# Sparse-edge index and placement arithmetic moved from GpSimd to ScalarE, with a re-based rule table, a DVE-computed degree factor, reordered GpSimd setup and a shifted first-hop step schedule

A Trainium2 kernel in raw Bass, reviewed for correctness before it was run.

## The reference

~~~python
import numpy as np
import jax
import jax.numpy as jnp
def _softmax(x, axis=-1):
    return jax.nn.softmax(x, axis=axis)
def _gelu(x):
    return jax.nn.gelu(x, approximate=True)
def _silu(x):
    return jax.nn.silu(x)
def _sigmoid(x):
    return jax.nn.sigmoid(x)
def _layernorm(x, axis=-1, eps=1e-05):
    m = jnp.mean(x, axis=axis, keepdims=True)
    v = jnp.var(x, axis=axis, keepdims=True)
    return (x - m) / jnp.sqrt(v + eps)
def _scatter_add(tgt, idx, src, axis=0):
    return tgt.at[idx].add(src)
def _segment_sum(src, seg, n):
    return jax.ops.segment_sum(src, seg, n)
kernel_name = 'mk_gnn_resnorm_d1_gnn_r32_c59dbb'
def setup_inputs(seed: int=0):
    np.random.seed(seed)
    _w = jnp.asarray
    def _rec_inputs():
        import jax
        import jax.numpy as jnp
        _gk = jax.random.key(seed)
        x = -0.0003713 + 1 * jax.random.normal(jax.random.fold_in(_gk, 1), (3125, 256), jnp.float32)
        src = jax.random.randint(jax.random.fold_in(_gk, 2), (50000,), 0, 3125, jnp.int32)
        dst = jax.random.randint(jax.random.fold_in(_gk, 3), (50000,), 0, 3125, jnp.int32)
        _o = jnp.argsort(dst, stable=True)
        src = src[_o]
        dst = dst[_o]
        edge_type_8 = jax.random.randint(jax.random.fold_in(_gk, 12), (50000,), 0, 8, jnp.int32)
        return (x, src, dst, edge_type_8)
    x, src, dst, edge_type_8 = _rec_inputs()
    def _L0_gnn_setup():
        import jax, jax.numpy as jnp
        import numpy as np
        N, E = (50000, 25000)
        IN = HID = OUT = 256
        K = 3
        def _gcn_norm(edge_index, num_nodes):
            row, col = (edge_index[0], edge_index[1])
            deg = jax.ops.segment_sum(jnp.ones((edge_index.shape[1],), jnp.float32), col, num_segments=num_nodes)
            dis = jnp.where(deg > 0, jax.lax.rsqrt(jnp.maximum(deg, 1.0)), 0.0)
            return dis[row] * dis[col]
        def _tagconv(x, src, dst, norm, W, b):
            out = x @ W[0]
            h = x
            for k in range(1, K + 1):
                msg = norm[:, None] * h[src]
                h = jax.ops.segment_sum(msg, dst, num_segments=x.shape[0])
                out = out + h @ W[k]
            return out + b
        key = jax.random.key(seed)
        ks = jax.random.split(key, 9)
        s = 0.02
        return {'x': jax.random.normal(ks[0], (N, IN), dtype=jnp.float32), 'edge_index': jax.random.randint(ks[1], (2, E), 0, N, dtype=jnp.int32), 'edge_type': jax.random.randint(ks[2], (E,), 0, 8, dtype=jnp.int32), 'W1': jax.random.normal(ks[3], (K + 1, IN, HID), dtype=jnp.float32) * s, 'b1': jnp.zeros((HID,), dtype=jnp.float32), 'W2': jax.random.normal(ks[4], (K + 1, HID, HID), dtype=jnp.float32) * s, 'b2': jnp.zeros((HID,), dtype=jnp.float32), 'W3': jax.random.normal(ks[5], (K + 1, HID, OUT), dtype=jnp.float32) * s, 'b3': jnp.zeros((OUT,), dtype=jnp.float32)}
    _L0_gnn_all = _L0_gnn_setup()
    _L0_gnn_in = {k: v for k, v in _L0_gnn_all.items() if k in ('W1', 'b1', 'W2', 'b2', 'W3', 'b3')}
    del _L0_gnn_all
    return {'x': x, 'src': src, 'dst': dst, 'edge_type_8': edge_type_8, 'L0_gnn_W1': _L0_gnn_in['W1'], 'L0_gnn_b1': _L0_gnn_in['b1'], 'L0_gnn_W2': _L0_gnn_in['W2'], 'L0_gnn_b2': _L0_gnn_in['b2'], 'L0_gnn_W3': _L0_gnn_in['W3'], 'L0_gnn_b3': _L0_gnn_in['b3']}
def reference(x, src, dst, edge_type_8, L0_gnn_W1, L0_gnn_b1, L0_gnn_W2, L0_gnn_b2, L0_gnn_W3, L0_gnn_b3):
    import jax
    import jax.numpy as jnp
    def _L0_gnn_ref(x, edge_index, edge_type, W1, b1, W2, b2, W3, b3):
        import jax, jax.numpy as jnp
        import numpy as np
        N, E = (50000, 25000)
        IN = HID = OUT = 256
        K = 3
        def _gcn_norm(edge_index, num_nodes):
            row, col = (edge_index[0], edge_index[1])
            deg = jax.ops.segment_sum(jnp.ones((edge_index.shape[1],), jnp.float32), col, num_segments=num_nodes)
            dis = jnp.where(deg > 0, jax.lax.rsqrt(jnp.maximum(deg, 1.0)), 0.0)
            return dis[row] * dis[col]
        def _tagconv(x, src, dst, norm, W, b):
            out = x @ W[0]
            h = x
            for k in range(1, K + 1):
                msg = norm[:, None] * h[src]
                h = jax.ops.segment_sum(msg, dst, num_segments=x.shape[0])
                out = out + h @ W[k]
            return out + b
        src, dst = (edge_index[0], edge_index[1])
        norm = _gcn_norm(edge_index, x.shape[0])
        h = jax.nn.relu(_tagconv(x, src, dst, norm, W1, b1))
        h = jax.nn.relu(_tagconv(h, src, dst, norm, W2, b2))
        return _tagconv(h, src, dst, norm, W3, b3)
    edge_index = jnp.stack([src, dst])
    x = _layernorm(x + _L0_gnn_ref(x, edge_index, edge_type_8, L0_gnn_W1, L0_gnn_b1, L0_gnn_W2, L0_gnn_b2, L0_gnn_W3, L0_gnn_b3), axis=-1)
    return x
_drawn_inputs = setup_inputs
def setup_inputs(seed=0):
    import zlib
    import numpy as np
    out = dict(_drawn_inputs(seed))
    spreads = {'L0_gnn_b1': (0.0, 0.544), 'L0_gnn_b2': (0.0, 0.1), 'L0_gnn_b3': (0.0, 0.1)}
    factors = {'L0_gnn_W1': 3.608}
    for name, (base, spread) in spreads.items():
        noise = np.random.default_rng([zlib.crc32(name.encode()), seed]).standard_normal(out[name].shape)
        drawn = base * np.exp(spread * noise) if base else spread * noise
        out[name] = jnp.asarray(drawn.astype(out[name].dtype))
    for name, factor in factors.items():
        out[name] = (out[name] * factor).astype(out[name].dtype)
    return out
~~~

## The kernel before

This version passed the check below.

Parts that the change does not touch are left out, as marked.

~~~python
from contextlib import ExitStack
import concourse.bass as bass
from concourse import mybir
P = 128
N = 3125
E = 50000
F = 256
NT = 25
NP = NT * P
TAIL = N - (NT - 1) * P
EVEN = TAIL // 16 * 16
WIN = 128
GRAN = 16
GD = 5
GS = 4
GW = GS * GD
TD = 19
ND = TD * P
DENSE = [*range(TD), NT - 1]
TAILAT = (NT - 1) * P
BH = GS * -(-ND // GW)
BT = TAILAT // GD
NTB = -(-N // GD) - BT
NW = BH + NTB
NG = -(-NW // GS)
NC = BH * GD
TC = TAILAT - BT * GD
NQ = 3
QW = 5
QK = -(-BH // P)
HALF = 64
GH = 32
GV = 5
PG = 2
PW = PG * GV
PF = PW - 1
NPAIR = -(-(N - ND) // (PG * GH))
NE = NPAIR * PW
NR = NE + NTB
NHOP = 2 * (NT - 1 - TD)
NGA = NHOP * PF
NST = GV * (NT - TD)
LONG = ((0, 2), (0, 0), (1, 0))
WG = WIN // GRAN
FULL = (GV - 1) * WG
NSLOT, NFIRST = 24, 16
SGW = 18
FIRST = {3: 2, 5: 5, 6: 7, 8: 10, 9: 15, 11: 17, 12: 20, 14: 22, 15: 25, 16: 27, 18: 30}
STEPS = {4: 5, 8: 10, 11: 15, 15: 20, 19: 25}
JZ = 1536
HP = 125
HN = N // HP
HV = HN + 1
KQ = 2
QB = 2 * QW + 1
MID = (GD - 1) / 2
VALID = MID * MID + 0.5
KEYS = NT * GD
BV = 8
NB = -(-NW // BV)
NO = 3
CST = 22
SPREAD = 17
RULED = 24
OUTSIDE = 4096.0
LONGER = {2: 5, 5: 10, 8: 15, 12: 20, 15: 25, 18: 30}
LAST = {4: 5, 8: 10, 11: 15, 15: 20, 18: 25}
LAG = 3
LATER = (0, 2, 5, 9, 10, 15)
AHEAD = 9
BEHIND_P = {6: (4, 5), 7: (6,)}
KEYED = {("V", 0, 3, 5): 0, ("V", 0, 3, 15): 1}
BEHIND_V = {3: (0, 1), 5: (2, 3), 6: (4, 5), 7: (6,), 19: (7,), 21: (8,), 23: (9,), 24: (10,)}
SECOND = 11
MARKS = {("V", 0, 3, 1): 3, ("V", 0, 3, 3): 5, ("V", 0, 3, 5): 7, ("V", 0, 3, 9): 9, ("V", 0, 3, 18): 11, ("V", 0, 3, 22): 13}
SPLITS = {("V", 0, 3, 8): 3, ("V", 0, 3, 11): 4, ("V", 0, 3, 14): 5}
PAIRED = (6, 6, 2, 2)
MID_D, MID_G, LEAD = 8, 14, 16
NW1 = 6
AQ = (0, 1, 2)
VL = 2
RB = 4
SC = 64.0
SV = 16.0
EPS = 1e-5
XC = (0, 4, 8, 12, 17, 21, 25)
SX = 64.0
SW = 1024.0
NCH = -(-E // P)
PT = 9
LOW = 2.0 ** -5
HIGH = 60000.0
AMAX = 87.5
NAM = 4 * NT
ALU = mybir.AluOpType
ACT = mybir.ActivationFunctionType
AX = mybir.AxisListType
# ... lines 98 to 179 left out
def general_path(nc, x, edges, Ws, bb, vd, out, A8, bank, cst, dg, w, g, lnb, identf, onesf, S, s_msg):
# ... lines 181 to 218 left out
    DG = bank[7]
# ... lines 220 to 405 left out
def bass_tag_gnn_layernorm(nc, x, xt, table, heads, edges, Ws, bs, vd, vh, out):
    SCHED = schedule()
# ... lines 408 to 428 left out
    RING = ring(SCHED)
    HOPS = [(L, k) for L in range(3) for k in (2, 1, 0)]
# ... lines 431 to 436 left out
    with ExitStack() as ctx:
        def sb(name, shape, dt):
            return ctx.enter_context(nc.sbuf_tensor(name, shape, dt))
        def ps(name, shape, dt):
            return ctx.enter_context(nc.psum_tensor(name, shape, dt))
        def sem(name):
            return ctx.enter_context(nc.semaphore(name))
        A8 = sb("A8", [P, NT, NC], F8)
        AT = sb("AT", [P, NT, TC + HALF], F16)
        V = [sb(f"V{i}", [P, NT, 512], F16) for i in range(2)]
        SG = sb("SG", [P, NE, GH], F8)
        KS = sb("KS", [P, NR], I32)
        KD = sb("KD", [P, NR], F16)
# ... lines 450 to 454 left out
        GB = sb("GB", [P, NSLOT, 512], F16)
# ... lines 456 to 485 left out
        OB = w1[:, 0:NO * P * BV].rearrange("p (r u j v) -> p r u j v", r=NO, u=BV // VL, v=VL)
        iotaB = w1[:, 3072:3072 + P * VL].rearrange("p (j v) -> p j v", v=VL)
        KKb = w1[:, 3328:3328 + QK * P]
        OK = g2[:, 0:NO * KEYS * BV].rearrange("p (r u j v) -> p r u j v", r=NO, u=BV // VL, v=VL)
# ... lines 490 to 494 left out
        OH = v0[0:HP, 6400:6400 + HV * HALF].rearrange("p (u j v) -> p u j v", u=U2, v=VL)
        OQ = v0[0:HP, 8192:8192 + HV * QB].rearrange("p (u j v) -> p u j v", u=U2, v=VL)
        OG = v0[0:HP, 8704:8704 + HV * 4 * NPAIR].rearrange("p (u j v) -> p u j v", u=U2, v=VL)
# ... lines 498 to 505 left out
        G = g1[:, 8960:8960 + 4 * P * (QW + 1)].bitcast(I32).rearrange("p (q s e) -> p q s e", q=QW + 1, s=2)
# ... lines 507 to 529 left out
        PB = [bank[bank_of[e]] for e in range(len(p_of))]
        def first_acc(t):
            at = F * (t % 2) if t < len(PAIRED) else 0
            return bank[bank_of[pe_no[(0, 3, t)]]][0:P if t < NT - 1 else HALF, at:at + F]
        def x_part(c, half):
            a, b = XC[c], XC[c + 1]
            return (gT[:, a:b, :, half, :], xT[:, F * a:F * b].rearrange("p (t c n) -> p t c n", c=2, n=P))
        TB = bank[3:5]
        CB = bank[3]
        BB = bank[5:7]
        names = ("s_h s_w s_b s_cst s_cnt s_idx s_wk s_ki s_kt s_kb s_ka s_hs s_oh s_up s_og s_gc s_vis s_ev "
                 "s_ob s_dw s_pl5 s_rl s_wq s_wi s_deg s_dg s_sq s_cs s_whi s_xh s_xd s_pj s_pm s_sm s_c0 s_c5 s_hs64 s_ps s_a1 s_d1 s_a2 "
                 "s_v s_g s_tp s_th s_tl s_z s_ln s_sd s_o s_dd s_st s_ck s_pk s_flag s_turn s_lp "
                 "s_ld s_pl s_at s_at0 s_sg s_dl s_pc s_yg s_yh s_yl s_ps5 s_cp5 s_k5 s_t5 s_s5 s_gm s_nr s_wl").split()
        S = {n: sem(n) for n in names}
        t2 = w[:, 2:4, :]
        s_xl = [sem(f"s_xl{i}") for i in range(RB)]
        s_xt = [sem(f"s_xt{i}") for i in range(2)]
        s_x = [sem(f"s_x{i}") for i in range(len(XC) - 1)]
        s_ol = [sem(f"s_ol{i}") for i in range(RB)]
        s_msg = [sem(f"s_msg{i}") for i in range(9 * NQ)]
        s_gl = [sem(f"s_gl{i}") for i in range(QW + 1)]
        s_vd = [sem(f"s_vd{i}") for i in range(2)]
        s_gb = [sem(f"s_gb{i}") for i in range(NSLOT)]
        split = [w[:, i, :].bitcast(F16).rearrange("p (c h m) -> p c h m", c=2, h=2) for i in range(2)]
        def landings(L, t):
# ... lines 556 to 576 left out
        def _(sp):
# ... lines 578 to 589 left out
            def flip(L, t):
                if by_queue(L, t):
                    n = n_of[(L - 1, 0, t)]
                    sp.wait_ge(S["s_yl"], x_no[(L, t)] + 1)
                    sp.dma_start_transpose(gT[:, t].rearrange("p c h m -> p (c h) m"),
                                           split[n % 2].rearrange("p c h m -> p (c h m)")).then_inc(s_xt[n % 2], 16)
            def fetch_w(m):
                i = m
# ... lines 598 to 619 left out
            for L in range(3):
                sp.dma_start(bb[:, L, :], bs[L].rearrange("(a n) -> a n", a=1).broadcast_to([P, F])).then_inc(S["s_b"], 16)
            sp.wait_ge(S["s_pc"], SPREAD)
            sp.dma_start(ruled, rules).then_inc(S["s_rl"], 16)
            sp.wait_ge(S["s_dw"], 2)
            for c in range(3, len(XC) - 1):
# ... lines 626 to 662 left out
        def _(pool):
            iota = dict(channel_multiplier=0, allow_small_or_imprecise_dtypes=True)
            pool.memset(ones16[:, :], 1.0).then_inc(S["s_cst"], 1)
            pool.iota(iotaB, pattern=[[1, P], [0, VL]], base=0, **iota).then_inc(S["s_cst"], 1)
            pool.iota(iotaQ, pattern=[[1, QB], [0, VL]], base=0, **iota).then_inc(S["s_cst"], 1)
            pool.memset(gb[0:HALF, 512:512 + 3 * P], 1.0).then_inc(S["s_cst"], 1)
            pool.wait_ge(S["s_cst"], 4)
            pool.affine_select(out=m_low, in_=m_low, compare_op=ALU.is_gt, fill=0.0, base=0,
                               pattern=[[1, P]], channel_multiplier=-1).then_inc(S["s_cst"], 1)
            pool.affine_select(out=m_from, in_=m_from, compare_op=ALU.is_ge, fill=0.0, base=0,
                               pattern=[[-1, P]], channel_multiplier=1).then_inc(S["s_cst"], 1)
            pool.affine_select(out=m_past, in_=m_past, compare_op=ALU.is_gt, fill=0.0, base=-HALF,
                               pattern=[[1, P]], channel_multiplier=-1).then_inc(S["s_cst"], 1)
            pool.wait_ge(S["s_cst"], 5)
            pool.affine_select(out=m_low, in_=m_low, compare_op=ALU.is_ge, fill=0.0, base=HALF,
                               pattern=[[-1, P]], channel_multiplier=1).then_inc(S["s_cst"], 1)
            for j, (step, first) in enumerate(((PG * GH, ND), (PG * GH, ND + PG * GH), (PG * GH, ND + GH),
                                               (GD, BT * GD))):
                pool.iota(iotaG[:, NPAIR * j:NPAIR * (j + 1), :], pattern=[[step, NPAIR], [0, VL]], base=first - JZ,
                          **iota).then_inc(S["s_cst"], 1)
            pool.iota(thr[:, 0, :], pattern=[[GD * P, QW]], base=0, channel_multiplier=GD,
                      allow_small_or_imprecise_dtypes=True).then_inc(S["s_cst"], 1)
            pool.memset(identf[:, :], 0.0).then_inc(S["s_cst"], 1)
            pool.wait_ge(S["s_cst"], 14)
            pool.tensor_scalar(thr[:, 1, :], thr[:, 0, :], MID, 0.0, ALU.add, ALU.add).then_inc(S["s_cst"], 1)
            pool.affine_select(out=identf[:, :], in_=identf[:, :], compare_op=ALU.not_equal, fill=1.0, base=0,
                               pattern=[[-1, P]], channel_multiplier=1).then_inc(S["s_cst"], 1)
            pool.iota(thS[:, :], pattern=[[-2, GD + 1]], base=GD, **iota).then_inc(S["s_cst"], 1)
            pool.memset(less[:, :], -1.0).then_inc(S["s_pc"], 1)
            pool.wait_ge(S["s_pc"], 1)
            pool.affine_select(out=less[:, :], in_=less[:, :], compare_op=ALU.is_ge, fill=-float(FULL), base=NPAIR - 1,
                               pattern=[[0, 1]], channel_multiplier=-1).then_inc(S["s_pc"], 1)
            pool.wait_ge(S["s_pc"], 2)
            pool.affine_select(out=less[:, :], in_=less[:, :], compare_op=ALU.is_ge, fill=-1.0, base=2 * NPAIR - 1,
                               pattern=[[0, 1]], channel_multiplier=-1).then_inc(S["s_pc"], 1)
            pool.memset(onesf[:, :], 1.0).then_inc(S["s_cst"], 1)
            pool.wait_ge(S["s_idx"], 1)
            for q in range(QW):
                pool.indirect_dma_start(G[:, q, :, :].rearrange("p s e -> p (s e)"), None, table[:, :],
                                        bass.IndirectOffsetOnAxis(ap=idx[:, q:q + 1], axis=0)).then_inc(s_gl[q], 16)
            pool.memset(mine, 0.0).then_inc(S["s_pc"], 1)
            pool.memset(rules, 0.0).then_inc(S["s_pc"], 1)
            pool.memset(places, 0.0).then_inc(S["s_pl5"], 1)
            pool.wait_ge(S["s_pl5"], 1)
            pool.affine_select(out=places, in_=places, compare_op=ALU.not_equal, fill=1.0, base=GD - 1,
                               pattern=[[-1, GD * P + GD - 1]], channel_multiplier=GD).then_inc(S["s_pl5"], 1)
            by = rules[:, :, 0:NE].rearrange("p d (u m) -> p d u m", m=PW)
            to = mine[:, :, 0:NE].rearrange("p j (u m) -> p j u m", m=PW)
            pool.wait_ge(S["s_pc"], 5)
            for d, a, b in ((0, 1, 1), (1, GRAN, -GRAN), (2, 1, -1), (7, -GRAN * FULL, -1)):
                pool.memset(by[:, d, :, GV - 1], float(a)).then_inc(S["s_pc"], 1)
                pool.memset(by[:, d, :, GV], float(b)).then_inc(S["s_pc"], 1)
            pool.iota(by[:, 6, :, 0:GV - 1], pattern=[[0, NPAIR], [WG, GV - 1]], base=0, **iota).then_inc(S["s_pc"], 1)
            pool.iota(by[:, 6, :, GV + 1:PW], pattern=[[0, NPAIR], [WG, GV - 1]], base=0, **iota).then_inc(S["s_pc"], 1)
            pool.iota(rules[:, 3, 0:NE].rearrange("p (g v) -> p g v", v=GV), pattern=[[GH, NE // GV], [0, GV]],
                      base=ND, **iota).then_inc(S["s_pc"], 1)
            pool.iota(rules[:, 3, NE:NR], pattern=[[GD, NTB]], base=BT * GD, **iota).then_inc(S["s_pc"], 1)
            def picked(z, j, n, width, value=1.0):
                pool.affine_select(out=z, in_=z, compare_op=ALU.not_equal, fill=value, base=-NPAIR * j,
                                   pattern=[[-1, n], [0, width]], channel_multiplier=1).then_inc(S["s_pc"], 1)
            picked(to[:, 0], 0, NPAIR, PW)
            picked(to[:, 1], 2, NPAIR, PW)
            picked(to[:, 2, :, 0:GV - 1], 0, NPAIR, GV - 1)
            picked(to[:, 2, :, GV + 1:PW], 1, NPAIR, GV - 1)
            picked(mine[:, 2, NE:NR].unsqueeze(2), 3, NTB, 1)
            picked(to[:, 3, :, GV - 1:GV], 0, NPAIR, 1, -float(GRAN))
            picked(to[:, 3, :, GV:GV + 1], 1, NPAIR, 1, float(GRAN))
            pool.iota(place, pattern=[[1, P]], base=0, **iota).then_inc(S["s_pc"], 1)
            for n, many in enumerate((float(E), 0.0, 17.0, float(E))):
                pool.memset(want[:, n:n + 1], many).then_inc(S["s_cst"], 1)
            steps5 = 0
            def done5(ins):
                nonlocal steps5
                steps5 += 1
                ins.then_inc(S["s_ps5"], 1)
                pool.wait_ge(S["s_ps5"], steps5)
            def factors():
                pool.wait_ge(S["s_dg"], 4)
                pool.wait_ge(S["s_c0"], 1)
                pool.tensor_scalar(cst[:, 1, :], cst[:, 0, :], SC, 0.0, ALU.mult, ALU.add).then_inc(S["s_cs"], 1)
                pool.tensor_scalar(cst[:, 7, :], dg[:, 7, :], 0.5 / SX, 0.0, ALU.mult, ALU.add).then_inc(S["s_sm"], 1)
                pool.tensor_scalar(cst[:, 3, :], dg[:, 5, :], 2.0 / SV, 0.0, ALU.mult, ALU.add).then_inc(S["s_cs"], 1)
                pool.tensor_scalar(cst[:, 4, :], dg[:, 5, :], 2.0 / (SV * SC), 0.0, ALU.mult,
                                   ALU.add).then_inc(S["s_cs"], 1)
                pool.memset(AT[:, :, TC + TAIL:TC + HALF], 0.0).then_inc(S["s_at0"], 1)
            def fetch_edges():
                pool.wait_ge(S["s_cp5"], 2)
                done5(pool.tensor_scalar(mid[:, 0:1], per[:, 4:5], float(FULL), per[:, 5:6], ALU.add, ALU.min))
                done5(pool.tensor_scalar(idx[0:NR, QW:QW + 1], mid[:, 0:1], per[:, 0:1], per[:, 6:7], ALU.mult,
                                         ALU.add))
                pool.indirect_dma_start(G[0:NR, QW, :, :].rearrange("p s e -> p (s e)"), None, table[:, :],
                                        bass.IndirectOffsetOnAxis(ap=idx[0:NR, QW:QW + 1], axis=0))\
                    .then_inc(s_gl[QW], 16)
            def place_edges():
                pool.wait_ge(S["s_pc"], RULED + 1)
                done5(pool.tensor_scalar(mid[:, 1:2], mid[:, 0:1], per[:, 1:2], per[:, 7:8], ALU.mult, ALU.add))
                done5(pool.tensor_scalar(place, place, per[:, 2:3], mid[:, 1:2], ALU.mult, ALU.add))
                done5(pool.tensor_scalar(place, place, -1.0, 0.0, ALU.max, ALU.min))
                done5(pool.tensor_scalar(place, place, OUTSIDE, per[:, 3:4], ALU.mult, ALU.subtract))
            def pass_edges():
                pool.wait_ge(S["s_ki"], 1)
                pool.wait_ge(s_gl[QW], 16)
                pool.tensor_copy(wf[0:NR, 0:P], G[0:NR, QW, 0, :]).then_inc(S["s_k5"], 1)
                done5(pool.tensor_copy(wf[0:NR, P:2 * P], G[0:NR, QW, 1, :]))
                pool.tensor_tensor(wf[0:NR, P:2 * P], wf[0:NR, P:2 * P], place, ALU.add).then_inc(S["s_k5"], 1)
            def enlarged(t):
                r = P if t < NT - 1 else HALF
                pool.wait_ge(S["s_a2"], t + 1)
                if t >= RB:
                    pool.wait_ge(S["s_v"], t - RB + 1)
                pool.tensor_scalar(t1[0:r, t % RB, :], V[0][0:r, t, 0:F], SC, 0.0, ALU.mult,
                                   ALU.add).then_inc(S["s_hs64"], 1)
            pool.wait_ge(S["s_dg"], 3)
            done5(pool.tensor_scalar(dg[:, 4, :], dg[:, 0, :], 1.0, 0.0, ALU.min, ALU.add))
            pool.tensor_tensor(cst[:, 0, :], dg[:, 3, :], dg[:, 4, :], ALU.mult).then_inc(S["s_c0"], 1)
            pool.wait_ge(S["s_kt"], 1)
            for t in range(RB):
                enlarged(t)
            factors()
            for t in range(RB, 6):
                enlarged(t)
            fetch_edges()
            for t in range(6, 9):
                enlarged(t)
            place_edges()
            for t in range(9, 12):
                enlarged(t)
            pass_edges()
            for t in range(12, NT):
                enlarged(t)
            pool.wait_ge(S["s_s5"], 2)
            for h, (L, k) in enumerate(HOPS):
                pool.wait_ge(s_vd[vbuf[(L, k + 1)]], 16 * (NT + 1) * (h // 2 + 1))
                was = None
                for st in (it[3] for it in SCHED if it[:3] == ("G", L, k)):
                    for d, p in fetches(st):
                        slot, _, before = RING[fetched(L, k) + d]
# ... lines 800 to 808 left out
        def _(act):
            act.wait_ge(S["s_cst"], 1)
            act.activation(lnb[:, 0, 0:1], ones16[:, 0:1], ACT.Sign)
            act.wait_ge(S["s_w"], 16)
            act.activation(Whl[:, 0, :, 3, 0:F], W3, ACT.Copy, scale=SW).then_inc(S["s_whi"], 1)
            def x_high(c):
                act.wait_ge(s_x[c], 16)
                if XC[c + 1] > 17:
                    act.wait_ge(S["s_ki"], QK // KQ)
                if XC[c + 1] > 21:
                    act.wait_ge(S["s_k5"], 2)
                high, xs = x_part(c, 0)
                act.activation(high, xs, ACT.Copy, scale=SX).then_inc(S["s_xh"], 1)
            def w_high(u, high, scratch):
                act.wait_ge(s_xl[u % RB], 16 * (u // RB + 1))
                act.activation(high, xr[:, u % RB, :], ACT.Copy, scale=SV).then_inc(S["s_wi"], 1)
                act.wait_ge(S["s_wi"], 2 * u + 1)
                if u >= 2:
                    act.wait_ge(S["s_wq"], u - 1)
                act.activation(scratch, high, ACT.Copy, scale=SC).then_inc(S["s_wi"], 1)
            def scale_start(k, t):
                act.wait_ge(S["s_pj"], s_no[(0, k, t)] + 1)
                acc = PB[pe_no[(0, k, t)]][:, 0:512 if t < NT - 1 else F]
                act.activation(acc, acc, ACT.Copy, scale=cst[:, 7, t:t + 1]).then_inc(S["s_pm"], 1)
            for c in range(3):
                x_high(c)
            for u in range(2):
                w_high(u, Whl[:, 0, u % 2, 2, 0:F], g[:, 2 + u % 2, :])
            act.wait_ge(S["s_cst"], 17)
            for q in AQ:
                act.wait_ge(S["s_dl"], q + 1)
                for i in range(GD + 1):
                    n = (q * (GD + 1) + i) * P
                    act.activation(v0[:, n:n + P], gf[:, q * P:(q + 1) * P], ACT.Sign, scale=2.0,
                                   bias=thS[:, i:i + 1], accum_out=cS[:, q, i:i + 1]).then_inc(S["s_sg"], 1)
            act.wait_ge(S["s_cst"], 18)
            act.activation(lnb[:, 1, 0:2], onesf[:, :], ACT.Sqrt)
            act.wait_ge(S["s_gc"], 1)
            act.wait_ge(S["s_pc"], 3)
            act.activation(found[:, :], bank[5][0:4 * NPAIR, 0:1], ACT.Relu, bias=less[:, :]).then_inc(S["s_cp5"], 1)
            act.wait_ge(S["s_dg"], 1)
            act.activation(dg[:, 2, :], dg[:, 1, :], ACT.Sqrt).then_inc(S["s_sq"], 1)
            def kept(c):
# ... lines 852 to 862 left out
            def last_rows(i):
                act.wait_ge(S["s_ev"], groups_of(i)[-1] + 1)
                if i == TD:
                    act.wait_ge(S["s_at0"], 1)
                    act.activation(AT[HALF:P, NT - 1, :], AT[0:HALF, NT - 1, :], ACT.Copy,
                                   scale=1.0 / SC).then_inc(S["s_at"], 1)
                    return
                act.activation(A8[HALF:P, NT - 1, i * P:(i + 1) * P], A8[0:HALF, NT - 1, i * P:(i + 1) * P], ACT.Copy,
                               scale=1.0 / SC, saturate=False).then_inc(S["s_at"], 1)
            def scaled(ms):
                act.wait_ge(S["s_nr"], turn(ms[0]) + 1)
                for m in ms:
                    ln = lnb[0:rows(order[(2, 0)][m]), spot(m), :]
                    y = g[0:rows(order[(2, 0)][m]), m % RB, :]
                    act.activation(y, y, ACT.Identity, scale=ln[:, 9:10], bias=ln[:, 10:11]).then_inc(S["s_o"], 1)
            was = None
            for it in trailing(SCHED, 0, 2):
                if was == ("V", 0, 3, 3):
                    act.wait_ge(S["s_gc"], 2)
                    act.activation(per[:, :], bank[7][0:NR, 0:8], ACT.Copy).then_inc(S["s_cp5"], 1)
                if KEYED.get(was) == 1:
                    kept(1)
                if was and was[:3] == ("V", 0, 3):
                    for gi in BEHIND_V.get(was[3], ()):
                        columns(gi)
                        if gi == groups_of(0)[-1]:
                            last_rows(0)
                if was == ("V", 0, 3, 3):
                    act.wait_ge(S["s_cs"], 4)
                    act.wait_ge(S["s_sm"], 1)
                    act.activation(cst[HALF:P, 7, NT - 1:NT], cst[0:HALF, 7, NT - 1:NT], ACT.Copy).then_inc(S["s_sm"], 1)
                    act.activation(cst[HALF:P, 4, NT - 1:NT], cst[0:HALF, 4, NT - 1:NT], ACT.Copy).then_inc(S["s_sm"], 1)
                if was in SPLITS:
                    x_high(SPLITS[was])
# ... lines 897 to 911 left out
                if it[0] == "T":
# ... lines 913 to 917 left out
                    act.activation(gT[:, t, :, 0, :], TB[j % 2][:, 0:F].rearrange("p (c m) -> p c m", c=2),
                                   ACT.Copy, scale=1.0 / SC).then_inc(S["s_th"], 1)
                    continue
                what, L, k, t = it
                e = pe_no[(L, k, t)]
                if (L, k) == (0, 3):
                    if what == "V":
# ... lines 925 to 927 left out
                        act.activation(V[0][0:r, t, 0:F], first_acc(t), ACT.Copy,
                                       scale=cst[0:r, 5, t:t + 1]).then_inc(S["s_a2"], 1)
                    continue
                if what == "V":
# ... lines 932 to 934 left out
                    act.activation(V[vbuf[(L, k)]][0:r, t, 0:F], PB[e][0:r, 0:F], ACT.Copy,
                                   scale=1.0 / SC).then_inc(S["s_a2"], 1)
                    n = n_of[(L, k, t)]
                    if (L, k) == (0, 2) and 1 <= n <= RB:
                        u = 1 + n
                        w_high(u, Whl[:, 0, u % 2, 2 - u // 2, 0:F], g[:, 2 + u % 2, :])
                    if k == 1 and L < 2 and n < 8:
                        act.wait_ge(S["s_vis"], NG)
                        act.wait_ge(S["s_s5"], 2 + -(-NE // SGW))
                        w_high(NW1 + n + 8 * L, Whl[:, (L + 1) % 2, n // 4, n % 4, 0:F], w[:, 2 + n % 2, :])
                    continue
# ... lines 946 to 962 left out
                else:
                    sc = cst[0:r, 4, t:t + 1]
                act.activation(t1[0:r, e % RB, :], lo, ACT.Copy, scale=sc).then_inc(S["s_a1"], 1)
                if k == 0 and by_queue(L + 1, t) and L < 2:
                    n = n_of[(L, k, t)]
                    act.wait_ge(S["s_yg"], x_no[(L + 1, t)] + 1)
                    act.activation(split[n % 2][:, :, 0, :], g[:, n % 2, :].rearrange("p (c m) -> p c m", c=2),
                                   ACT.Copy, scale=1.0 / SC).then_inc(S["s_yh"], 1)
                if k == 0 and L == 2:
                    n = n_of[(L, k, t)]
# ... lines 973 to 984 left out
        def _(pe):
            def emptied(was):
                if was[1] > 0:
                    pe.wait_ge(S["s_v"], v_no[was] + 1)
                else:
                    pe.wait_ge(S["s_d1"], pe_no[was] - NT + 1)
            def build(gi):
                if gi == 1:
# ... lines 993 to 1004 left out
                mm.then_inc(S["s_vis"], 1)
            pe.wait_ge(S["s_cst"], 1)
            for i in range(HN):
                pe.wait_ge(S["s_oh"], 2 + (i >= 2 * (U2 // 2)))
                mm = pe.matmul(bank[0][0:HALF, 0:QB], OH[:, i // VL, :, i % VL], OQ[:, i // VL, :, i % VL],
                               start=(i == 0), stop=(i == HN - 1), skip_group_check=True)
            mm.then_inc(S["s_cnt"], 1)
            pe.wait_ge(S["s_cst"], 8)
            pe.wait_ge(S["s_up"], 1)
            for n, (m, a) in enumerate(((m_low, 1), (m_from, 0), (m_past, 2))):
# ... lines 1015 to 1146 left out
            def work(it, within={}):
# ... lines 1148 to 1211 left out
                elif k < 3:
# ... lines 1213 to 1216 left out
                    for n, a in enumerate(order[(L, k + 1)] if t == 0 else range(NT)):
# ... lines 1218 to 1230 left out
                        if (L, k) == (0, 2):
                            pe.wait_ge(S["s_at"], t + 1)
                        mm = pe.matmul(acc[:, 0:F], A8[:, a, t * P:(t + 1) * P], src[:, a, 0:F], start=False,
                                       stop=(n == NT - 1), skip_group_check=True)
# ... lines 1235 to 1271 left out
        def _(dve):
            kk = 0
            def link(ins):
                nonlocal kk
                kk += 1
                ins.then_inc(S["s_wk"], 1)
                dve.wait_ge(S["s_wk"], kk)
            dve.memset(hI[:, HN:HV], 0).then_inc(S["s_hs"], 1)
# ... lines 1280 to 1287 left out
            dve.tensor_copy(hqf, hq).then_inc(S["s_hs"], 1)
            dve.tensor_scalar(hs, hI, float(-JZ), 0.0, ALU.add, ALU.add).then_inc(S["s_hs"], 1)
            dve.wait_ge(S["s_cst"], 3)
            dve.wait_ge(S["s_hs"], 5)
            def headed(ap, u0, u1, n):
                return (ap.rearrange("p (u v) -> p u v", v=VL)[:, u0:u1, :].unsqueeze(2)
                        .broadcast_to([HP, u1 - u0, n, VL]))
            def marks(ap, u0, u1, n):
                return ap[0:HP, 0:n, :].unsqueeze(1).broadcast_to([HP, u1 - u0, n, VL])
            dve.tensor_tensor(OQ, marks(iotaQ, 0, U2, QB), headed(hqf, 0, U2, QB), ALU.is_gt).then_inc(S["s_oh"], 1)
# ... lines 1298 to 1302 left out
            dve.wait_ge(S["s_cnt"], 2)
            dve.tensor_scalar(idx[:, 0:QW], bank[7][:, 0:QW], -1.0, 0.0, ALU.add, ALU.max).then_inc(S["s_idx"], 1)
            dve.wait_ge(S["s_cst"], 12)
            dve.wait_ge(S["s_hs"], 6)
            dve.tensor_tensor(OG, marks(iotaG, 0, U2, 4 * NPAIR), headed(hs, 0, U2, 4 * NPAIR),
                              ALU.is_gt).then_inc(S["s_og"], 1)
            dve.wait_ge(S["s_whi"], 1)
            dve.scalar_tensor_tensor(Whl[:, 0, :, 3, F:512], W3, SW, Whl[:, 0, :, 3, 0:F], ALU.mult,
                                     ALU.subtract).then_inc(S["s_wl"], 1)
            def x_low(c):
                dve.wait_ge(S["s_xh"], c + 1)
                (high, xs), (low, _) = x_part(c, 0), x_part(c, 1)
                dve.scalar_tensor_tensor(low, xs, SX, high, ALU.mult, ALU.subtract).then_inc(S["s_xd"], 1)
            def w_low(u, low, scratch):
                dve.wait_ge(S["s_wi"], 2 * u + 2)
                dve.scalar_tensor_tensor(low, xr[:, u % RB, :], SV * SC, scratch, ALU.mult,
                                         ALU.subtract).then_inc(S["s_wq"], 1)
            for c in range(2):
                x_low(c)
            def distance(q):
                dve.wait_ge(s_gl[q], 16)
                dve.tensor_tensor(gf[:, q * P:(q + 1) * P], G[:, q, 1, :], thr[:, 1, q:q + 1].broadcast_to([P, P]),
                                  ALU.subtract).then_inc(S["s_dl"], 1)
                dve.wait_ge(S["s_dl"], q + 1)
            def degrees(q):
                for i in range(GD):
# ... lines 1329 to 1332 left out
            def keyed(c, half):
                n = KQ * P
                def part(ap, at):
                    return ap[:, at:at + n].rearrange("p (q e) -> p q e", q=KQ)
                s_ = G[:, KQ * c:KQ * (c + 1), 0, :]
# ... lines 1338 to 1345 left out
                link(dve.scalar_tensor_tensor(kf, ai, float(GD), dl, ALU.mult, ALU.add))
                dve.scalar_tensor_tensor(part(keys[c], 0), sq, VALID, kf, ALU.max, ALU.add).then_inc(S["s_ki"], 1)
            def kept(c):
                n = KQ * P
                dve.wait_ge(S["s_kt"], c + 1)
                dve.tensor_scalar(KKb[:, n * c:n * (c + 1)], TB[0][:, 0:n], MID - VALID, None,
                                  ALU.add).then_inc(S["s_kb"], 1)
            dve.wait_ge(S["s_cst"], 15)
            distance(0)
            for u in range(2):
# ... lines 1356 to 1363 left out
            keyed(0, 1)
            dve.wait_ge(S["s_sg"], len(AQ) * (GD + 1))
            link(dve.tensor_tensor(cD[:, :, :], cS[:, :, 0:GD], cS[:, :, 1:GD + 1], ALU.subtract))
            dve.tensor_scalar(dgw[:, 0:len(AQ), :], cD[:, :, :], 0.5, None, ALU.mult).then_inc(S["s_dw"], 1)
            dve.wait_ge(S["s_dw"], 2)
            dve.tensor_copy(dgh[:, :, :], dgw[:, :, :]).then_inc(S["s_dw"], 1)
            x_low(2)
            nd = 0
            def dl_(ins):
                nonlocal nd
                nd += 1
                ins.then_inc(S["s_dd"], 1)
                dve.wait_ge(S["s_dd"], nd)
            dve.wait_ge(S["s_deg"], 1)
            dve.tensor_scalar(dg[:, 1, :], bank[7][:, 0:NT], 1.0, None, ALU.max).then_inc(S["s_dg"], 1)
            dve.tensor_copy(dg[:, 0, :], bank[7][:, 0:NT]).then_inc(S["s_dg"], 1)
            dve.wait_ge(S["s_dg"], 1)
            dve.reciprocal(dg[:, 3, :], dg[:, 1, :]).then_inc(S["s_dg"], 1)
            kept(0)
            dve.wait_ge(S["s_sq"], 1)
            dl_(dve.reciprocal(dg[:, 5, :], dg[:, 2, :]))
            dl_(dve.tensor_tensor(dg[:, 6, :], dg[:, 5, :], dg[:, 1, :], ALU.mult))
            dl_(dve.tensor_tensor(dg[:, 7, :], dg[:, 6, :], dg[:, 2, :], ALU.add))
            dve.wait_ge(S["s_c0"], 1)
            dve.scalar_tensor_tensor(cst[:, 5, :], dg[:, 7, :], 0.5 * SV / (SX * SW), cst[:, 0, :], ALU.mult,
                                     ALU.mult).then_inc(S["s_c5"], 1)
            dve.scalar_tensor_tensor(cst[:, 6, :], dg[:, 7, :], 0.5 * SV * SC / (SX * SW), cst[:, 0, :], ALU.mult,
                                     ALU.mult).then_inc(S["s_c5"], 1)
            dve.tensor_scalar(cst[:, 2, :], dg[:, 7, :], 0.5 * SC, None, ALU.mult).then_inc(S["s_cs"], 1)
            dve.reciprocal(dg[:, 5, :], dg[:, 7, :]).then_inc(S["s_dg"], 1)
            nb = 0
            def onehots(gi):
                nonlocal nb
                while nb < NB and BV * nb <= GS * (gi + 1) - 1:
# ... lines 1398 to 1403 left out
                    U = BV // VL
# ... lines 1405 to 1411 left out
            def chosen(c):
                p0, p1 = SGW * c, min(SGW * c + SGW, NE)
                if c == 0:
                    dve.wait_ge(S["s_s5"], 2)
                dve.tensor_tensor(SG[:, p0:p1, :], iotaB[:, 0:GH, 0].unsqueeze(1).broadcast_to([P, p1 - p0, GH]),
                                  KD[:, p0:p1].unsqueeze(2).broadcast_to([P, p1 - p0, GH]),
                                  ALU.is_equal, saturate=False).then_inc(S["s_s5"], 1)
            dve.wait_ge(S["s_b"], 48)
            nst = nam = 0
            def largest(col, ap, axis):
                nonlocal nst
                dve.tensor_reduce(stat[:, col:col + 1], ap, axis, ALU.max,
                                  apply_absolute_value=True).then_inc(S["s_st"], 1)
                nst += 1
            def verdict(part):
# ... lines 1427 to 1430 left out
                else:
                    dve.wait_ge(S["s_pk"], 2)
                    dl_(dve.tensor_copy(chk[0:1, 24:28], CB[0:1, 128:132]))
                    dl_(dve.tensor_tensor(chk[0:1, 28:32], chk[0:1, 24:28], want[:, 0:4], ALU.not_equal))
                    dve.tensor_reduce(flag[:, 0:1], chk[0:1, 28:32], AX.X, ALU.max).then_inc(S["s_flag"], 1)
            def verdict_maxima():
                assert nam == NAM
# ... lines 1438 to 1460 left out
            def turned():
                dve.wait_ge(S["s_t5"], 1)
                dve.tensor_copy(KS[:, :], TB[1][:, 0:NR]).then_inc(S["s_s5"], 1)
                dve.tensor_copy(KD[:, :], TB[1][:, P:P + NR]).then_inc(S["s_s5"], 1)
            def tail_keys():
                s_, d_ = KS[:, NE:NR], KD[:, NE:NR]
                ai, bi = tk[:, 0, :].bitcast(I32), tk[:, 1, :].bitcast(I32)
                dl, sq, kf = tk[:, 2, :], tk[:, 3, :], tk[:, 4, :]
                dve.wait_ge(S["s_s5"], 2)
                dve.wait_ge(S["s_ka"], QK // KQ)
                dve.wait_ge(S["s_kb"], QK // KQ)
# ... lines 1472 to 1480 left out
            for it in trailing([it for it in SCHED if it[0] != "S"], 4, 6):
# ... lines 1482 to 1518 left out
                if (L, k) == (0, 3):
                    if what == "V":
# ... lines 1521 to 1525 left out
                        dve.scalar_tensor_tensor(lo, first_acc(t), cst[0:r, 6, t:t + 1], t1[0:r, t % RB, :], ALU.mult,
                                                 ALU.subtract).then_inc(S["s_v"], 1)
                    continue
                r = low_half(PB[e], t)[1]
# ... lines 1530 to 1643 left out
def kernel(**inputs):
# ... lines 1645 to 1666 left out
    ap = {k: nc.dram_tensor("in_" + k, v.shape, _mybir.dt.from_np(v.dtype), kind="ExternalInput").ap()
          for k, v in arrays.items()}
    out = nc.dram_tensor("out_0", (N, F), _mybir.dt.float32, kind="ExternalOutput").ap()
    vd = [nc.dram_tensor(f"vd{i}", (NP, F), _mybir.dt.float32, kind="Internal").ap() for i in range(2)]
    vh = [nc.dram_tensor(f"vh{i}", (TAILAT + HALF, 2 * F), _mybir.dt.float16, kind="Internal").ap() for i in range(2)]
# ... lines 1672 to 1676 left out
~~~

## The change

The change takes small serial work off the GpSimd queue. The start index and in-range offset of each sparse edge window are now computed by ScalarE between its first-layer evacuations, as `Relu` and `Identity` activations. The rule rows and selection matrix are rewritten so that `min`/`max` clamps become one-sided ReLUs. The factor `cst[:, 0, :]` becomes one VectorE instruction, the first table gathers are issued before the `less` constants are built, and `FIRST` delays two groups of gather steps by one dense tile.

~~~diff
--- before.py
+++ after.py
@@ -44,9 +44,9 @@
 WG = WIN // GRAN
 FULL = (GV - 1) * WG
 NSLOT, NFIRST = 24, 16
 SGW = 18
-FIRST = {3: 2, 5: 5, 6: 7, 8: 10, 9: 15, 11: 17, 12: 20, 14: 22, 15: 25, 16: 27, 18: 30}
+FIRST = {3: 2, 5: 5, 6: 7, 8: 10, 9: 15, 11: 17, 12: 20, 14: 22, 16: 25, 17: 27, 18: 30}
 STEPS = {4: 5, 8: 10, 11: 15, 15: 20, 19: 25}
 JZ = 1536
 HP = 125
 HN = N // HP
@@ -59,11 +59,12 @@
 BV = 8
 NB = -(-NW // BV)
 NO = 3
 CST = 22
-SPREAD = 17
-RULED = 24
+SPREAD = 19
+RULED = 29
 OUTSIDE = 4096.0
+NEVER = -1048576.0
 LONGER = {2: 5, 5: 10, 8: 15, 12: 20, 15: 25, 18: 30}
 LAST = {4: 5, 8: 10, 11: 15, 15: 20, 18: 25}
 LAG = 3
 LATER = (0, 2, 5, 9, 10, 15)
@@ -539,9 +540,9 @@
         BB = bank[5:7]
         names = ("s_h s_w s_b s_cst s_cnt s_idx s_wk s_ki s_kt s_kb s_ka s_hs s_oh s_up s_og s_gc s_vis s_ev "
                  "s_ob s_dw s_pl5 s_rl s_wq s_wi s_deg s_dg s_sq s_cs s_whi s_xh s_xd s_pj s_pm s_sm s_c0 s_c5 s_hs64 s_ps s_a1 s_d1 s_a2 "
                  "s_v s_g s_tp s_th s_tl s_z s_ln s_sd s_o s_dd s_st s_ck s_pk s_flag s_turn s_lp "
-                 "s_ld s_pl s_at s_at0 s_sg s_dl s_pc s_yg s_yh s_yl s_ps5 s_cp5 s_k5 s_t5 s_s5 s_gm s_nr s_wl").split()
+                 "s_ld s_pl s_at s_at0 s_sg s_dl s_pc s_yg s_yh s_yl s_ps5 s_cp5 s_k5 s_t5 s_s5 s_gm s_nr s_ix s_mi s_pd s_wl").split()
         S = {n: sem(n) for n in names}
         t2 = w[:, 2:4, :]
         s_xl = [sem(f"s_xl{i}") for i in range(RB)]
         s_xt = [sem(f"s_xt{i}") for i in range(2)]
@@ -687,20 +688,20 @@
             pool.tensor_scalar(thr[:, 1, :], thr[:, 0, :], MID, 0.0, ALU.add, ALU.add).then_inc(S["s_cst"], 1)
             pool.affine_select(out=identf[:, :], in_=identf[:, :], compare_op=ALU.not_equal, fill=1.0, base=0,
                                pattern=[[-1, P]], channel_multiplier=1).then_inc(S["s_cst"], 1)
             pool.iota(thS[:, :], pattern=[[-2, GD + 1]], base=GD, **iota).then_inc(S["s_cst"], 1)
+            pool.memset(onesf[:, :], 1.0).then_inc(S["s_cst"], 1)
+            pool.wait_ge(S["s_idx"], 1)
+            for q in range(QW):
+                pool.indirect_dma_start(G[:, q, :, :].rearrange("p s e -> p (s e)"), None, table[:, :],
+                                        bass.IndirectOffsetOnAxis(ap=idx[:, q:q + 1], axis=0)).then_inc(s_gl[q], 16)
             pool.memset(less[:, :], -1.0).then_inc(S["s_pc"], 1)
             pool.wait_ge(S["s_pc"], 1)
             pool.affine_select(out=less[:, :], in_=less[:, :], compare_op=ALU.is_ge, fill=-float(FULL), base=NPAIR - 1,
                                pattern=[[0, 1]], channel_multiplier=-1).then_inc(S["s_pc"], 1)
             pool.wait_ge(S["s_pc"], 2)
             pool.affine_select(out=less[:, :], in_=less[:, :], compare_op=ALU.is_ge, fill=-1.0, base=2 * NPAIR - 1,
                                pattern=[[0, 1]], channel_multiplier=-1).then_inc(S["s_pc"], 1)
-            pool.memset(onesf[:, :], 1.0).then_inc(S["s_cst"], 1)
-            pool.wait_ge(S["s_idx"], 1)
-            for q in range(QW):
-                pool.indirect_dma_start(G[:, q, :, :].rearrange("p s e -> p (s e)"), None, table[:, :],
-                                        bass.IndirectOffsetOnAxis(ap=idx[:, q:q + 1], axis=0)).then_inc(s_gl[q], 16)
             pool.memset(mine, 0.0).then_inc(S["s_pc"], 1)
             pool.memset(rules, 0.0).then_inc(S["s_pc"], 1)
             pool.memset(places, 0.0).then_inc(S["s_pl5"], 1)
             pool.wait_ge(S["s_pl5"], 1)
@@ -708,16 +709,19 @@
                                pattern=[[-1, GD * P + GD - 1]], channel_multiplier=GD).then_inc(S["s_pl5"], 1)
             by = rules[:, :, 0:NE].rearrange("p d (u m) -> p d u m", m=PW)
             to = mine[:, :, 0:NE].rearrange("p j (u m) -> p j u m", m=PW)
             pool.wait_ge(S["s_pc"], 5)
-            for d, a, b in ((0, 1, 1), (1, GRAN, -GRAN), (2, 1, -1), (7, -GRAN * FULL, -1)):
+            for d, a, b in ((1, -GRAN, GRAN), (2, 1, -1), (7, -GRAN * FULL, -1)):
                 pool.memset(by[:, d, :, GV - 1], float(a)).then_inc(S["s_pc"], 1)
                 pool.memset(by[:, d, :, GV], float(b)).then_inc(S["s_pc"], 1)
+            pool.memset(by[:, 5, :, GV - 1:GV + 1], -float(FULL)).then_inc(S["s_pc"], 1)
+            for z in (by[:, 5, :, 0:GV - 1], by[:, 5, :, GV + 1:PW], rules[:, 5, NE:NR]):
+                pool.memset(z, NEVER).then_inc(S["s_pc"], 1)
             pool.iota(by[:, 6, :, 0:GV - 1], pattern=[[0, NPAIR], [WG, GV - 1]], base=0, **iota).then_inc(S["s_pc"], 1)
             pool.iota(by[:, 6, :, GV + 1:PW], pattern=[[0, NPAIR], [WG, GV - 1]], base=0, **iota).then_inc(S["s_pc"], 1)
-            pool.iota(rules[:, 3, 0:NE].rearrange("p (g v) -> p g v", v=GV), pattern=[[GH, NE // GV], [0, GV]],
-                      base=ND, **iota).then_inc(S["s_pc"], 1)
-            pool.iota(rules[:, 3, NE:NR], pattern=[[GD, NTB]], base=BT * GD, **iota).then_inc(S["s_pc"], 1)
+            pool.iota(rules[:, 3, 0:NE].rearrange("p (g v) -> p g v", v=GV), pattern=[[-GH, NE // GV], [0, GV]],
+                      base=-ND - int(OUTSIDE), **iota).then_inc(S["s_pc"], 1)
+            pool.iota(rules[:, 3, NE:NR], pattern=[[-GD, NTB]], base=-BT * GD - int(OUTSIDE), **iota).then_inc(S["s_pc"], 1)
             def picked(z, j, n, width, value=1.0):
                 pool.affine_select(out=z, in_=z, compare_op=ALU.not_equal, fill=value, base=-NPAIR * j,
                                    pattern=[[-1, n], [0, width]], channel_multiplier=1).then_inc(S["s_pc"], 1)
             picked(to[:, 0], 0, NPAIR, PW)
@@ -726,8 +730,12 @@
             picked(to[:, 2, :, GV + 1:PW], 1, NPAIR, GV - 1)
             picked(mine[:, 2, NE:NR].unsqueeze(2), 3, NTB, 1)
             picked(to[:, 3, :, GV - 1:GV], 0, NPAIR, 1, -float(GRAN))
             picked(to[:, 3, :, GV:GV + 1], 1, NPAIR, 1, float(GRAN))
+            pool.wait_ge(S["s_pc"], RULED - 3)
+            picked(to[:, 2, :, GV - 1:GV + 1], 2, NPAIR, 2)
+            picked(to[:, 3, :, GV - 1:GV], 2, NPAIR, 1, float(GRAN))
+            picked(to[:, 3, :, GV:GV + 1], 2, NPAIR, 1, -float(GRAN))
             pool.iota(place, pattern=[[1, P]], base=0, **iota).then_inc(S["s_pc"], 1)
             for n, many in enumerate((float(E), 0.0, 17.0, float(E))):
                 pool.memset(want[:, n:n + 1], many).then_inc(S["s_cst"], 1)
             steps5 = 0
@@ -745,24 +753,16 @@
                 pool.tensor_scalar(cst[:, 4, :], dg[:, 5, :], 2.0 / (SV * SC), 0.0, ALU.mult,
                                    ALU.add).then_inc(S["s_cs"], 1)
                 pool.memset(AT[:, :, TC + TAIL:TC + HALF], 0.0).then_inc(S["s_at0"], 1)
             def fetch_edges():
-                pool.wait_ge(S["s_cp5"], 2)
-                done5(pool.tensor_scalar(mid[:, 0:1], per[:, 4:5], float(FULL), per[:, 5:6], ALU.add, ALU.min))
-                done5(pool.tensor_scalar(idx[0:NR, QW:QW + 1], mid[:, 0:1], per[:, 0:1], per[:, 6:7], ALU.mult,
-                                         ALU.add))
+                pool.wait_ge(S["s_ix"], 1)
                 pool.indirect_dma_start(G[0:NR, QW, :, :].rearrange("p s e -> p (s e)"), None, table[:, :],
                                         bass.IndirectOffsetOnAxis(ap=idx[0:NR, QW:QW + 1], axis=0))\
                     .then_inc(s_gl[QW], 16)
-            def place_edges():
-                pool.wait_ge(S["s_pc"], RULED + 1)
-                done5(pool.tensor_scalar(mid[:, 1:2], mid[:, 0:1], per[:, 1:2], per[:, 7:8], ALU.mult, ALU.add))
-                done5(pool.tensor_scalar(place, place, per[:, 2:3], mid[:, 1:2], ALU.mult, ALU.add))
-                done5(pool.tensor_scalar(place, place, -1.0, 0.0, ALU.max, ALU.min))
-                done5(pool.tensor_scalar(place, place, OUTSIDE, per[:, 3:4], ALU.mult, ALU.subtract))
             def pass_edges():
                 pool.wait_ge(S["s_ki"], 1)
                 pool.wait_ge(s_gl[QW], 16)
+                pool.wait_ge(S["s_pd"], 4)
                 pool.tensor_copy(wf[0:NR, 0:P], G[0:NR, QW, 0, :]).then_inc(S["s_k5"], 1)
                 done5(pool.tensor_copy(wf[0:NR, P:2 * P], G[0:NR, QW, 1, :]))
                 pool.tensor_tensor(wf[0:NR, P:2 * P], wf[0:NR, P:2 * P], place, ALU.add).then_inc(S["s_k5"], 1)
             def enlarged(t):
@@ -771,11 +771,8 @@
                 if t >= RB:
                     pool.wait_ge(S["s_v"], t - RB + 1)
                 pool.tensor_scalar(t1[0:r, t % RB, :], V[0][0:r, t, 0:F], SC, 0.0, ALU.mult,
                                    ALU.add).then_inc(S["s_hs64"], 1)
-            pool.wait_ge(S["s_dg"], 3)
-            done5(pool.tensor_scalar(dg[:, 4, :], dg[:, 0, :], 1.0, 0.0, ALU.min, ALU.add))
-            pool.tensor_tensor(cst[:, 0, :], dg[:, 3, :], dg[:, 4, :], ALU.mult).then_inc(S["s_c0"], 1)
             pool.wait_ge(S["s_kt"], 1)
             for t in range(RB):
                 enlarged(t)
             factors()
@@ -783,9 +780,8 @@
                 enlarged(t)
             fetch_edges()
             for t in range(6, 9):
                 enlarged(t)
-            place_edges()
             for t in range(9, 12):
                 enlarged(t)
             pass_edges()
             for t in range(12, NT):
@@ -874,10 +870,34 @@
                 for m in ms:
                     ln = lnb[0:rows(order[(2, 0)][m]), spot(m), :]
                     y = g[0:rows(order[(2, 0)][m]), m % RB, :]
                     act.activation(y, y, ACT.Identity, scale=ln[:, 9:10], bias=ln[:, 10:11]).then_inc(S["s_o"], 1)
+            def asked():
+                act.wait_ge(S["s_cp5"], 2)
+                act.activation(mid[:, 0:1], per[:, 4:5], ACT.Relu, scale=-1.0, bias=per[:, 5:6]).then_inc(S["s_mi"], 1)
+                act.wait_ge(S["s_mi"], 1)
+                act.activation(idx[0:NR, QW:QW + 1], mid[:, 0:1], ACT.Identity, scale=-1.0,
+                               bias=per[:, 6:7]).then_inc(S["s_ix"], 1)
+                act.activation(mid[:, 1:2], mid[:, 0:1], ACT.Identity, scale=per[:, 1:2],
+                               bias=per[:, 7:8]).then_inc(S["s_mi"], 1)
+            def placed(n):
+                if n == 0:
+                    act.wait_ge(S["s_mi"], 2)
+                    act.wait_ge(S["s_pc"], RULED + 1)
+                    ins = act.activation(place, place, ACT.Identity, scale=per[:, 2:3], bias=mid[:, 1:2])
+                else:
+                    act.wait_ge(S["s_pd"], n)
+                    if n < 3:
+                        ins = act.activation(place, place, ACT.Relu, scale=-1.0, bias=float(n - 1))
+                    else:
+                        ins = act.activation(place, place, ACT.Identity, scale=OUTSIDE, bias=per[:, 3:4])
+                ins.then_inc(S["s_pd"], 1)
             was = None
             for it in trailing(SCHED, 0, 2):
+                if was == ("V", 0, 3, 4):
+                    asked()
+                if was and was[:3] == ("V", 0, 3) and 5 <= was[3] < 9:
+                    placed(was[3] - 5)
                 if was == ("V", 0, 3, 3):
                     act.wait_ge(S["s_gc"], 2)
                     act.activation(per[:, :], bank[7][0:NR, 0:8], ACT.Copy).then_inc(S["s_cp5"], 1)
                 if KEYED.get(was) == 1:
@@ -1378,8 +1398,11 @@
             dve.tensor_scalar(dg[:, 1, :], bank[7][:, 0:NT], 1.0, None, ALU.max).then_inc(S["s_dg"], 1)
             dve.tensor_copy(dg[:, 0, :], bank[7][:, 0:NT]).then_inc(S["s_dg"], 1)
             dve.wait_ge(S["s_dg"], 1)
             dve.reciprocal(dg[:, 3, :], dg[:, 1, :]).then_inc(S["s_dg"], 1)
+            dve.wait_ge(S["s_dg"], 3)
+            dve.scalar_tensor_tensor(cst[:, 0, :], dg[:, 0, :], 1.0, dg[:, 3, :], ALU.min,
+                                     ALU.mult).then_inc(S["s_c0"], 1)
             kept(0)
             dve.wait_ge(S["s_sq"], 1)
             dl_(dve.reciprocal(dg[:, 5, :], dg[:, 2, :]))
             dl_(dve.tensor_tensor(dg[:, 6, :], dg[:, 5, :], dg[:, 1, :], ALU.mult))
~~~

## The check

The check is the build for the chip, then a run in the instruction-level simulator with its race detector on. The run must end, and the outputs must be finite and agree with the reference within bounds. The ways it can end:

A. it passes
B. a data race: two accesses to the same memory (SBUF, PSUM or DRAM) that nothing orders, a PSUM bank conflict among them
C. a semaphore race: a wait that different increments can meet, or an increment or clear that is not ordered with a wait and can change what the wait sees
D. deadlock or hang: instructions wait on each other for ever, whether the build finds the cycle, the simulator stops, or the run times out
E. NaN or inf turns up in an output or on the way
F. wrong values: finite, but they differ from the reference by more than the check allows
G. a read of memory that was never written or still holds another tile's data, or an access out of bounds
H. the build refuses the kernel: no space, an operand or instruction that the hardware rules do not allow, or a check of the builder such as low-precision accumulation
I. the chip stops the program with an error

## The review, before the run

**1. Algebra of the window start.** The selection columns and `per` columns pair as `mine[:, j]` to `per[:, 4+j]`. That pairing is inferred from the old formulas.
- The old value was `min(f0+FULL, f2)`. The new R is `Relu(per5 - per4)` = relu(f2 - 32 - f0), and `idx` = per6 - R.
- In the two middle columns per6 is now f2, from `picked(to[:, 2, :, GV - 1:GV + 1], 2, NPAIR, 2)`. f2 - relu(f2-32-f0) equals the old minimum.
- Elsewhere per5 holds `NEVER` (-2^20) plus at most a few thousand, so R = 0 and idx = per6, as before. Tail rows have per4 = 0 and per5 = NEVER, which also gives R = 0.

**2. Algebra of the placement.**
- Column GV-1: -16R - 512 - 16·f0 + 16·f2 equals the old 16·(mid - 32 - f0).
- Column GV: 16R - 1 + 16·f1 - 16·f2 equals the old value.
- The flipped signs in `(1, -GRAN, GRAN)` match the two new `to[:, 3]` picks.
- For integer p, relu(-p) then relu(1-a) gives 1 inside and 0 outside. `OUTSIDE*b + per3` with per3 = -base - 4096 gives -base or -base - 4096, as before.
- All values are integers well inside fp32. The table already held odd numbers above 3070, so it is not a 16-bit float type.

**3. `s_pc` counts.**
- `less` gives 3, `mine` 4, `rules` 5.
- Three rule pairs reach 11, the four d=5 memsets 15, d=6 17 and d=3 19. That is `SPREAD = 19`, so the `ruled` DMA follows every rule write.
- Seven picks reach 26, which is `RULED - 3`. The second selects on `to[:, 3]` therefore follow the first ones.
- Three more picks reach 29 = `RULED`, and `place` reaches 30 = `RULED + 1`, which `placed(0)` awaits.
- The d=5 memsets cover columns 0..3, 4..5, 6..9 and `NE:NR` without overlap.

**4. `s_cst`.** `onesf` is still increment 18, and the total is still 22. `less` still makes `s_pc` 1 to 3, and ScalarE waits for 3 before `found`.

**5. New semaphores.**
- `s_mi` rises to 1, is awaited, then rises to 2 and is awaited by `placed(0)`.
- `s_ix` reaches 1 before the gather reads `idx`.
- `s_pd` goes 1 to 4. Each in-place pass on `place` waits for the previous one, and `pass_edges` waits for 4.
- Each has a single incrementing engine. The total is about 153 semaphores.

**6. Order on ScalarE.** `per` is written after `("V", 0, 3, 3)`. `asked()` comes after tile 4 and waits `s_cp5` 2. `placed` runs after tiles 5 to 8. `pass_edges` follows `enlarged(11)`, so GpSimd waits for work ScalarE issues well before tile 11. `x_high(5)` waits `s_k5` 2 only after tile 14. No cycle appears.

**7. Reuse.** `place` has been live since its iota, so the new writer opens no earlier lifetime. GpSimd's final read still precedes `s_k5` 2, and ScalarE's reads of `per` and `mid` precede `s_pd` 4.

**8. `cst[:, 0, :]`.** `wait_ge(S["s_dg"], 3)` covers both `dg[:, 0]` and `dg[:, 3]`. min(deg,1)·recip is the old product. `s_c0` still precedes `cst[:, 5]` and `factors()`. `dg[:, 4]` loses its writer, and no shown line reads it.

**9. GpSimd step counter.** `steps5` is local and now reaches 1. No other shown engine waits on `s_ps5`.

**10. ScalarE operands.** `Relu` and `Identity` are the cheap functions that the Trainium skill (ScalarE: Activation LUTs) describes as filler in every table set. Immediate biases are only 0.0 and 1.0. An `Identity` result goes to the int32 `idx`, with exact integer values.

**11. `FIRST`.** Steps 25 and 27 move from positions 15 and 16 to 16 and 17. The map stays monotone and still ends at 30 = `NST`. The visible engine loops and `RING` derive from `SCHED`, so they move together.

The least trusted place is the `FIRST` shift, because `schedule()`, the bank assignment and the ring code are not shown. Next is the float bias 1.0 on `Relu` and the int32 output.

A 81%, B 4%, C 2%, D 4%, E 1%, F 4%, G 1%, H 3%, I 0%.

Forecast: A

## The result

The version passed the check. It also gave the right result on a Trainium2 chip.

## Which parts matter

Each of these was run through the same check:

- the change without its part at lines 698 to 730 (from `pool.memset(onesf[:, :], 1.0).then_inc(S["s_cst"], 1)`) of the kernel before: failed with a data race ("RaceCondition: Single-core race (core 0) / WRITE(gT) without proper synchronization with prior op READ(gT) which is DVE instruction #17, but this WRITE is only synchronized with DVE instructions through #12. The current op is SDMA packets on SWDGE queue 0 (qPoolDynamic) engines 0,1,2,3,4,5,6,7,8,9,10,11,12,13,14,15 (#5 on engine 0). / Prior Instruction I-18850 : DVE TensorTensor wait:S[s_gl0]>=16 out=[dt.float32@V0_set+5120:[[6400, 128], [1, 128]]] in=[dt.int32@gT_set+4608:[[6400, 128], [1, 128]], dt.float32@thr_set+5:[[10, 128], [0, 128]]] op=AluOpType.")

## Why

The version passed the check and gave the right result on the chip. The riskiest places hold as follows.

**First gathers.** The moved gathers still follow `pool.wait_ge(S["s_idx"], 1)`, and each gather increments its own `s_gl[q]`. VectorE reads after `dve.wait_ge(s_gl[q], 16)`. In the shown code each slice `G[:, q]` for q below `QW` gets exactly one gather, so no second gather writes that slice behind the read.

The run with a part left out bears on this. The read in its report is at `gT_set+4608`. `G` starts at fp16 element 8960, which is fp32 element 4480, and adding 128 gives `G[:, 0, 1, :]`, the slice `distance(0)` reads. The racing write is SWDGE `#5 on engine 0`, ordered with VectorE only `through #12`.

Counted from zero, #5 is the sixth SWDGE DMA. The only sixth in the shown code is the `fetch_edges` gather, which writes `G[0:NR, QW]` from fp32 element 5760 and cannot overlap. The likely reading is that the old block came back while the new copy stayed, so q = 0 was gathered twice and the second gather waited only on `s_idx`. The source of that run is not printed, so this is an inference. If so, it shows that a second gather races. Lines 698 to 730 also hold the rule rows and the picks, but the report is of this race alone, so the run does not test them, nor the activations or the benefit of the earlier position.

**Rule counts on `s_pc`.** `less`, `mine` and `rules` give 5, six paired memsets 11, four row-5 memsets 15, row 6 gives 17 and row 3 gives 19, which is `SPREAD`. Seven picks give 26, which `pool.wait_ge(S["s_pc"], RULED - 3)` awaits before the in-place second picks. Three more give 29, and `place` gives 30 = `RULED + 1`. Leaving `SPREAD` at 17 would let the `ruled` DMA start before the two row-3 iotas had finished (not run).

**Window start.** With R = `Relu(per5 - per4)`, the middle columns give f2 - relu(f2 - 32 - f0), the old minimum of f0 + 32 and f2. Other columns hold `NEVER`, so R is 0. Without that fill, R would be relu(f2 - f0) in the pair columns and would shift their index (not run). The matmul joining `mine` and `rules` to `per` is not shown, so the pairing is inferred from the formulas.

**Placement.** The two `Relu` passes give 1 for a non-negative position and 0 for -1 or less. Multiplying by 4096 and adding `-base - 4096` gives `-base` or `-base - 4096`, as before. Dropping the `-int(OUTSIDE)` from the base would move every key by 4096 (not run).

**Order between engines.** ScalarE's earlier `per` write raises `s_cp5` to 2, which `asked()` awaits. `s_ix` then releases `fetch_edges`, and the four `s_pd` steps release `pass_edges`. ScalarE runs `asked()` after tile 4 and `placed` after tiles 5 to 8. `pass_edges` comes after `enlarged(11)`, so GpSimd waits on work that ScalarE issues without needing it.

**Degree factor.** `dve.wait_ge(S["s_dg"], 3)` covers `dg[:, 0, :]` and `dg[:, 3, :]` before `cst[:, 0, :]` is written, and `s_c0` still gates its shown readers.

The evidence does not isolate the `FIRST` shift, the new VectorE factor or the activations. It gives no timing.

## On a chip

The Trainium skill (ScalarE: Activation LUTs) says that a function missing from the active table set writes plausible wrong values without a fault, and that relu, identity and other cheap functions are in every set; nothing shown says whether the simulator models the tables. The run on the chip gave the right result, so for that run the values were right on hardware; speed is not reported.

## The review in hindsight

The forecast was right. The deciding steps were the counts and the algebra. The review took `s_pc` through 5, 11, 15, 17, 19, 26, 29 and 30 against `SPREAD`, `RULED - 3`, `RULED` and `RULED + 1`. It also showed that the one-sided `Relu` forms reproduce the old `min` and `max`, including the `NEVER` columns. Section 6 placed `asked()` and `placed` before the GpSimd waits, which answered the deadlock question for the shown code.

One gap is real. Section 4 treats the moved GpSimd block only through the increments of `onesf` and `less`. It does not say what keeps the moved gathers safe: they still wait on `s_idx`, and each slice of `G` below `QW` is gathered once. It also does not ask whether `less`, now behind the `s_idx` wait, could close a cycle. In the shown code VectorE's `s_idx` increment waits on `s_cnt` and does not need `found`. The run with a part left out raced on that gather buffer. The gap did not change the answer, since the printed version holds a single copy of that gather loop.

The review named the `FIRST` shift as least trusted. No run above tests it alone.

## What to carry to other kernels

When a block of DMAs is moved, check that exactly one copy remains and that each destination is written once before its readers. A second write guarded only by the index semaphore can race with the reader that the first write released. When setup work is re-counted, recount the semaphore to each wait that uses it. When clamps become one-sided activations, evaluate every column class, including those meant to stay inactive.
